# A change to a kernel

A Trainium2 kernel in Tile. Each change is traced through the code before it is run; then its result is given, and at the end why.

## The inputs

From the reference program:

~~~python
kernel_name = 'mk_xattn_seq_d1_seqx_r2_3ba68d'
~~~

The reference program's inputs, by name, type and shape:

~~~text
x: float32 [2, 2048, 512]
ctx_1024: float32 [2, 154, 512]
mask_BxS2_ik0: int32 [2, 154]
L0_xattn_ln0_w: float32 [512]
L0_xattn_ln0_b: float32 [512]
L0_xattn_qkv_w: float32 [1536, 512]
L0_xattn_sa_proj_w: float32 [512, 512]
L0_xattn_ln1_w: float32 [512]
L0_xattn_ln1_b: float32 [512]
L0_xattn_q_w: float32 [512, 512]
L0_xattn_k_w: float32 [512, 512]
L0_xattn_v_w: float32 [512, 512]
L0_xattn_ca_proj_w: float32 [512, 512]
L0_xattn_ln2_w: float32 [512]
L0_xattn_ln2_b: float32 [512]
L0_xattn_fc1_w: float32 [2048, 512]
L0_xattn_fc1_b: float32 [2048]
L0_xattn_fc2_w: float32 [512, 2048]
L0_xattn_fc2_b: float32 [512]
~~~

## The kernel

This version passes the check below. Parts that the changes do not touch are left out, as marked.

~~~python
import itertools
from contextlib import ExitStack
import concourse.bass as bass
import concourse.tile as tile
from concourse import mybir
from concourse._compat import with_exitstack
from concourse.masks import make_identity
F32 = mybir.dt.float32
F32R = mybir.dt.float32r
BF16 = mybir.dt.bfloat16
F16 = mybir.dt.float16
I32 = mybir.dt.int32
AF = mybir.ActivationFunctionType
ALU = mybir.AluOpType
AX = mybir.AxisListType
PSUM = bass.MemoryType.PSUM
P = 128
B, N, DIM = 2, 2048, 512
# ... lines 19 to 24 stand in the diff
BLK = 512
NBLK = N // BLK
TT = BLK // P
BLOCKS = [(b, n) for b in range(B) for n in range(NBLK)]
SCALE = HD ** -0.5
EPS = 1e-5
C1, C2 = 3.0, 11.0 / 128.0
GMAX = 40.0
KROWS = 3 * HD + 1
class Block:
    def __init__(self, ctx, tc, ins, out):
        self.ctx, self.tc, self.nc = ctx, tc, tc.nc
        self.i, self.out = ins, out
        nc = self.nc
        cp = ctx.enter_context(tc.tile_pool(name="const", bufs=1, reuse_waits="tile"))
        self.cp = cp
        self.ident = cp.tile([P, P], F32, name="ident")
        make_identity(nc, self.ident)
        self.nhalf = cp.tile([P, TT], F32, name="nhalf")
# ... lines 44 to 49 left out
    def split_chunk(self, stage, name, w, src, kc, c, n, tag="wst", bufs=None, eng=None,
                    hi_act=False):
        nc = self.nc
        st = stage.tile([P, n], F32, name=f"{name}_st_{kc}_{c}", tag=tag, bufs=bufs)
# ... lines 54 to 65 left out
    def norm(self, wk, xt, tag):
        nc = self.nc
        st = wk.tile([P, TT, 6], F32, f"st{tag}", "lnst")
# ... lines 69 to 80 left out
    def norm_T(self, wk, mm, z, which, tag):
# ... lines 82 to 84 left out
        for kc in range(KC):
# ... lines 86 to 96 left out
            nc.scalar.activation(zf, pt, AF.Identity,
                                 scale=self.lnp[:, 2 * which, kc:kc + 1],
                                 bias=self.lnp[:, 2 * which + 1, kc:kc + 1])
# ... lines 100 to 102 left out
    def split(self, pool, src, shape, tag):
        nc = self.nc
        hi = pool.tile(shape, F32R, name=f"h{tag}", tag="sph")
        lo = pool.tile(shape, F32R, name=f"l{tag}", tag="spl")
        nc.vector.tensor_copy(hi, src)
        nc.gpsimd.tensor_sub(lo, src, hi.bitcast(F32))
        return hi, lo
    def prod(self, pt, stat, mov, kcs=KC, start=True, stop=True):
        nc = self.nc
        k = 0
        for kc in range(kcs):
            for a, b in ((0, 0), (0, 1), (1, 0)):
                nc.tensor.matmul(pt, stat(kc)[a], mov(kc)[b], start=start and k == 0,
                                 stop=stop and k == 3 * kcs - 1)
                k += 1
class Work:
    TAGS = {"xt": 2, "z": 1, "zh": 2, "zl": 2, "g": 4, "gh": 3, "gl": 3}
    def __init__(self, pool, **bufs):
        self.pool, self.bufs = pool, {**self.TAGS, **bufs}
    def tile(self, shape, dtype, name, tag):
        return self.pool.tile(shape, dtype, name=name, tag=tag, bufs=self.bufs.get(tag, 2))
class Later:
    def __init__(self, lag):
        self.lag, self.queue = lag, []
    def add(self, f):
        self.queue.append(f)
        while len(self.queue) > self.lag:
            self.queue.pop(0)()
    def flush(self):
        while self.queue:
            self.queue.pop(0)()
class Fast:
    def __init__(self, ctx, blk):
        self.blk = blk
        tc, nc = blk.tc, blk.nc
        cp = ctx.enter_context(tc.tile_pool(name="fconst", bufs=1, side="right"))
# ... lines 139 to 146 stand in the diff
            for s, c in ((0, C1), (1, C2)):
                nc.gpsimd.memset(self.csq[HD * i:HD * (i + 1), s, i:i + 1], c)
        self.sel = cp.tile([P, 47], F32, name="sel")
        nc.vector.memset(self.sel, 0.0)
        nc.vector.memset(self.sel[:, 15:16], 1.0)
        nc.vector.memset(self.sel[:, 31:32], 1.0)
        self.QS = tc.dram_tile([B, 2, DIM, N], F16, name="QS")
        self.KS = tc.dram_tile([B, 2, DIM, N], F16, name="KS")
        self.G = tc.dram_tile([B, HEADS, N], F16, name="G")
        self.RD = tc.dram_tile([B, HEADS, N], F32, name="RD")
        self.SA = tc.dram_tile([B, HEADS, NBLK, HD, BLK], F32, name="SA")
    def split16(self, pool, pt, scale, n, tag, htag="gh"):
# ... lines 159 to 162 left out
        nc.vector.scalar_tensor_tensor(hl[:, 1, :], pt, scale, hl[:, 0, :], ALU.mult, ALU.subtract)
        nc.gpsimd.tensor_mul(sq, hl[:, 0, :], hl[:, 0, :])
        return hl, sq
    def norms(self, pt, s, sqs):
        for f in range(KC):
            self.blk.nc.tensor.matmul(pt[HD * f:HD * (f + 1), :], self.csq[:, s, :], sqs[f], start=True, stop=True,
                                      tile_position=(0, HD * f))
    def put_norms(self, dst, src):
        for f in range(KC):
            self.blk.nc.sync.dma_start(dst[4 * f:4 * f + 4], src[HD * f:HD * f + 4])
    def project(self, V):
        blk, tc, nc, ins = self.blk, self.blk.tc, self.blk.nc, self.blk.i
        with ExitStack() as es:
            wp = es.enter_context(tc.tile_pool(name="f1w", bufs=1, reuse_waits="tile"))
            sp = es.enter_context(tc.tile_pool(name="f1s", bufs=2, reuse_waits="tile"))
            wk = Work(sp, xt=1, g=3)
            ps = es.enter_context(tc.tile_pool(name="f1p", bufs=6, space=PSUM, reuse_waits="tile"))
            pn = es.enter_context(tc.tile_pool(name="f1n", bufs=1, space=PSUM, reuse_waits="tile"))
            mm = lambda name: ps.tile([P, BLK], F32, name=name, tag="mm")
            blocks = [(b, n) for b in range(B) for n in range(NBLK)]
            zs, xs = {}, {}
            def load(i):
                b, n = blocks[i]
                xs[i] = wk.tile([P, TT, DIM], F32, f"xfa{i}", "xt")
                for tt in range(TT):
                    r = n * BLK + tt * P
                    nc.sync.dma_start(xs[i][:, tt, :], ins["x"][b, r:r + P, :])
            def prep(i):
                zs[i] = blk.norm_T(wk, None if i else mm, blk.norm(wk, xs[i], f"fa{i}"), 0, f"fa{i}")
# ... lines 192 to 200 left out
            for i, (b, n) in enumerate(blocks):
# ... lines 202 to 204 left out
                if n == 0:
                    gq = sp.tile([P, N], F32, name=f"gq{b}", tag="gq", bufs=1)
                    km = sp.tile([P, NBLK + 1], F32, name=f"km{b}", tag="km")
# ... lines 208 to 212 left out
                for s, D in ((0, self.QS), (1, self.KS)):
                    nms.append(pn.tile([P, BLK], F32, name=f"n{t}_{s}", tag=f"n{s}"))
# ... lines 215 to 217 left out
                        pt = ps.tile([P, BLK], F32, name=f"pq{t}_{s}{f}", tag="mm")
# ... lines 219 to 228 left out
                    pt = ps.tile([P, BLK], F32, name=f"pv{t}_{tt}", tag="mm")
# ... lines 230 to 239 left out
                g16 = sp.tile([P, N], F16, name=f"g16{b}", tag="g16", bufs=1)
# ... lines 241 to 245 left out
        K, Q = (pool.tile([KROWS, N], F16, name=f"{o}st{i}") for o in "KQ")
        self.blk.nc.gpsimd.memset(K[3 * HD:, :], 1.0)
        self.st[i] = K, Q
# ... lines 249 to 251 left out
        K, Q = self.st[i % 2]
# ... lines 253 to 258 left out
    def attend(self, V, at):
        blk, tc, nc = self.blk, self.blk.tc, self.blk.nc
        with ExitStack() as es:
            qp = es.enter_context(tc.tile_pool(name="f2q", bufs=1, reuse_waits="tile"))
            sp = es.enter_context(tc.tile_pool(name="f2s", bufs=2, reuse_waits="tile"))
            pss = es.enter_context(tc.tile_pool(name="f2ps", bufs=2, space=PSUM, reuse_waits="tile"))
            psa = es.enter_context(tc.tile_pool(name="f2pa", bufs=1, space=PSUM, reuse_waits="tile"))
            NK, NQ, GRP, RING = N // P, N // 512, 3, 6
            ring = qp.tile([P, RING * NQ, 512], F32, name="ring")
            self.alloc_operands(qp, 1)
            st, sums = {"rest": []}, []
            LAST = B * HEADS - 1
            def bank(name, i):
                return psa.tile([P, 512], F32, name=name, tag=f"bank{i % 2}")
            def weigh(i, k):
                b, h = divmod(i, HEADS)
                r = slice(h * HD, (h + 1) * HD)
                c = (i * NK + k) % RING * NQ
                pk = ring[:, c:c + NQ, :]
                if k == 0:
                    st["av"] = bank(f"av{i}", i)
                    st["d"] = sp.tile([P, NQ, 512], F32, name=f"acc{i}", tag="acc")
                    st["p"] = sp.tile([P, NQ, 512], F32, name=f"accp{i}", tag="accp", bufs=1)
                    st["pd"] = st["pp"] = None
                av = st["av"]
                for q in range(NQ):
                    nc.tensor.matmul(av[32 * q:32 * q + 32, :], V[b][:, k, r], pk[:, q, :],
                                     start=k == 0, stop=k == NK - 1, tile_position=(0, 32 * q))
                w = "p" if k in (1, 3, 5, 8, 10, 12) else "d"
                e = nc.gpsimd if w == "p" else nc.vector
                if i == LAST and k >= NK - 2:
                    st["rest"].append(pk)
                elif st["p" + w] is None:
                    st["p" + w] = pk
                else:
                    e.tensor_add(st[w], st["p" + w], pk)
                    st["p" + w] = st[w]
                if k == NK - 1:
                    ao = sp.tile([P, 512], F32, name=f"ao{i}", tag="ao", bufs=1)
                    nc.vector.tensor_copy(ao, av)
                    nc.sync.dma_start(self.SA[b, h].rearrange("q d c -> (q d) c"), ao)
                    if i < LAST:
                        nc.vector.tensor_add(st["d"], st["d"], st["p"])
                        sums.append((i, [st["d"]]))
                    else:
                        sums.append((i, [st["d"], st["p"]] + st["rest"]))
            def total():
                i, accs = sums.pop(0)
                b, h = divmod(i, HEADS)
                den = bank(f"den{i}", i)
                for j, acc in enumerate(accs):
                    for q in range(NQ):
                        nc.tensor.matmul(den[32 * q:32 * q + 32, :], self.sel[:, 15 - h:47 - h], acc[:, q, :],
                                         start=j == 0, stop=j == len(accs) - 1, tile_position=(0, 32 * q))
                if h == 0:
                    st["den"] = sp.tile([P, 512], F32, name=f"dens{b}", tag="dens", bufs=1)
                    nc.vector.tensor_copy(st["den"], den)
                    return
                nc.vector.tensor_add(st["den"], st["den"], den)
                if h == HEADS - 1:
                    rd = st["den"]
                    nc.vector.reciprocal(rd, rd)
                    for q in range(NQ):
                        (nc.scalar if b else nc.sync).dma_start(self.RD[b, :, q * 512:(q + 1) * 512],
                                                                rd[32 * q:32 * q + HEADS, :])
# ... lines 324 to 333 left out
            for c in range(B * HEADS * NK * NQ):
# ... lines 335 to 343 left out
                if not group:
                    st["s"] = pss.tile([P, GRP, 512], F32, name=f"s{c}", tag="s")
# ... lines 346 to 354 left out
    def load_sa(self, pool, i):
        nc = self.blk.nc
        b, n = divmod(i, NBLK)
        tok = slice(n * BLK, (n + 1) * BLK)
        sa = pool.tile([P, KC, BLK], F32, name=f"sa3_{i}", tag="sa")
        rd = self.f3r.tile([P, KC, BLK], F32, name=f"rd3_{i}", tag="rd")
        for j in range(4):
            js = slice(j * HD, (j + 1) * HD)
            nc.sync.dma_start(sa[js], self.SA[b, j::4, n].rearrange("f d c -> d f c"))
            nc.sync.dma_start(rd[js], self.RD[b, j::4, tok].rearrange("(o f) t -> o f t", o=1)
                              .to_broadcast([HD, KC, BLK]))
        return sa, rd
    def split_sa(self, i, sa, rd):
        nc, sp = self.blk.nc, self.f3r
        ah = sp.tile([P, KC, BLK], F32R, name=f"ah3_{i}", tag="ah")
        al = sp.tile([P, KC, BLK], F32R, name=f"al3_{i}", tag="al")
        for f in range(KC):
            nc.vector.tensor_mul(sa[:, f, :], sa[:, f, :], rd[:, f, :])
            nc.vector.tensor_copy(ah[:, f, :], sa[:, f, :])
            (nc.vector if f % 2 else nc.gpsimd).tensor_sub(al[:, f, :], sa[:, f, :], ah[:, f, :].bitcast(F32))
        return ah, al
    def query(self, wk, banks, W, x1, A):
# ... lines 377 to 383 stand in the diff
                nc.sync.dma_start(X[i], rows(ins["x"], i))
            def proj(i):
                xt, (ah, al) = X[i], A.pop(i)
                for tt in range(TT):
                    pt = mm(f"pb3_{i}{tt}")
                    blk.prod(pt, lambda kc: (ah[:, kc, tt * P:(tt + 1) * P], al[:, kc, tt * P:(tt + 1) * P]),
                             lambda kc: [a[:, kc, :] for a in W["sa"]])
                    nc.vector.tensor_add(xt[:, tt, :], xt[:, tt, :], pt)
                T[i] = blk.norm(wk, xt, f"q3_{i}")
            def turn(i):
                T[i] = blk.norm_T(wk, mm, T[i], 1, f"q3_{i}")
            def queries(i, mm):
                b, n = BLOCKS[i]
                tok = slice(n * BLK, (n + 1) * BLK)
                zh, zl = T.pop(i)
                nm, sqs = banks.tile(f"n3_{i}", "den"), []
# ... lines 400 to 406 stand in the diff
                    pt = mm(f"pq3_{i}{f}")
                    for k in range(0, KC, 2):
                        blk.prod(pt, lambda kc: [w[:, k + kc, f * P:(f + 1) * P] for w in W["q"]],
                                 lambda kc: (zh[:, k + kc, :], zl[:, k + kc, :]), 2, k == 0, k == 2)
                        if k == 0:
                            yield
                    hl, sq = self.split16(sp, pt, SCALE, BLK, f"q3_{i}_{f}")
                    nc.sync.dma_start(self.QS[b, :, f * P:(f + 1) * P, tok].rearrange("s p t -> p s t"), hl)
                    sqs.append(sq)
                    later.add(close if f == KC - 1 else lambda: None)
                    yield
            later = Later(1)
            n = len(BLOCKS)
            load_x(0)
            A[1] = self.load_sa(sp, 1)
            for i in range(n + 2):
                if i + 1 < n:
                    load_x(i + 1)
                if i + 2 < n:
                    A[i + 2] = self.load_sa(sp, i + 2)
                if i < n:
                    proj(i)
                if i + 1 < n:
                    A[i + 1] = self.split_sa(i + 1, *A[i + 1])
                if i < n:
                    nc.sync.dma_start(rows(x1, i), X.pop(i))
                if i - 2 == n - 1:
                    self.load_q2(wk, 0)
# ... lines 435 to 448 stand in the diff
                if 0 <= i - 1 < n:
                    turn(i - 1)
            later.flush()
# ... lines 452 to 468 stand in the diff
                nc.vector.tensor_scalar_mul(dst, dst, -10000.0)
# ... lines 470 to 475 stand in the diff
            HW = DIM // 2
            sqs = []
            for wn, c in (("k", 0), ("k", 1), ("v", 0), ("v", 1)):
                w = blk.alloc_weight(sp, "fkv", KC, HW)
                for kc in range(KC):
                    blk.split_chunk(sp, f"f{wn}{c}", w, ins[f"{wn}_wT"][:, :, c * HW:(c + 1) * HW], kc, 0, HW,
                                    eng=nc.gpsimd)
                for _ in range(12):
# ... lines 484 to 496 stand in the diff
                    pt = bank[0](f"pk2{f}")[:, :B * S2]
                    blk.prod(pt, lambda kc: [a[:, kc, g * P:(g + 1) * P] for a in w],
                             lambda kc: (ch[:, kc, :], cl[:, kc, :]))
                    hl, sq = self.split16(sp, pt, 1.0, B * S2, f"k2{f}")
                    sqs.append(sq)
                    for i in range(4):
                        for s, o in ((0, 0), (1, 1), (0, 2)):
                            nc.sync.dma_start(K2[o * HD:(o + 1) * HD, 4 * f + i, :],
                                              hl[i * HD:(i + 1) * HD, s, :])
                    yield
            nm = bank[0]("nk2")[:, :B * S2]
# ... lines 508 to 522 stand in the diff
        tok = slice(n * BLK, (n + 1) * BLK)
        for half in range(2):
            hs = slice(half * HEADS // 2, (half + 1) * HEADS // 2)
            fs = slice(half * DIM // 2, (half + 1) * DIM // 2)
            q2 = wk.tile([KROWS, HEADS // 2, BLK], F16, f"q4_{i}{half}", ("zh", "z", "zh")[(2 * i + half) % 3])
            for s, at in ((0, 0), (0, 1), (1, 2)):
                nc.sync.dma_start(q2[at * HD:(at + 1) * HD],
# ... lines 530 to 562 stand in the diff
                r = wk.tile([P, BLK], F32, f"r4_{i}", "g")
                nc.vector.reciprocal(r, den)
                rd = rds.pop(i)
                for j in range(4):
                    nc.sync.dma_start(RD2[i, j], r[32 * j:32 * j + KC, :])
# ... lines 568 to 596 stand in the diff
                if half == 0:
                    pb[0] = banks.tile(f"pb4_{i}{tt}", "mm")
                blk.prod(pb[0], lambda kc: (ah[:, 2 * half + kc, tt * P:(tt + 1) * P],
                                            al[:, 2 * half + kc, tt * P:(tt + 1) * P]),
                         lambda kc: [a[:, 2 * half + kc, :] for a in wc], KC // 2, half == 0, half == 1)
                if half == 1:
                    nc.vector.tensor_add(xt[:, tt, :], xt[:, tt, :], pb[0])
                    if tt == TT - 1:
                        nc.sync.dma_start(rows(x2, i), xt)
            wc = blk.alloc_weight(wp, "fca", KC, DIM)
# ... lines 607 to 634 stand in the diff
                    if (i, f) in at:
                        at[i, f]()
            tail()
            for tt in range(TT):
                for half in range(2):
                    proj(n - 1, tt, half)
    def verdict(self):
        blk, tc, nc = self.blk, self.blk.tc, self.blk.nc
        for b in range(B):
            nc.vector.tensor_reduce(self.fl[:, B + b:B + b + 1], self.nq2[:, b, :], AX.X, ALU.max)
        nc.vector.tensor_add(self.fl[:, B:], self.fl[:, B:], self.km2)
        with tc.tile_pool(name="fv", bufs=1) as cp:
            m = cp.tile([P, 1], F32, name="vm")
            nc.vector.tensor_reduce(m, self.fl, AX.X, ALU.max)
            FD = tc.dram_tile([P, 1], F32, name="FD")
            nc.sync.dma_start(FD, m)
            r = cp.tile([1, P], F32, name="vr")
            nc.sync.dma_start(r, FD.rearrange("h o -> o h"))
            v = cp.tile([1, P], F32, name="vv")
# ... lines 654 to 658 left out
def general_attention(blk, x1, tag):
    tc, nc, ins = blk.tc, blk.nc, blk.i
# ... lines 661 to 663 left out
    with ExitStack() as es:
        vp = es.enter_context(tc.tile_pool(name=f"{tag}v", bufs=1, reuse_waits="tile"))
        V = [vp.tile([P, N // P, DIM], F32, name=f"{tag}V{b}") for b in range(B)]
        with ExitStack() as e1:
            wp = e1.enter_context(tc.tile_pool(name=f"{tag}w1", bufs=1, reuse_waits="tile"))
            sp = e1.enter_context(tc.tile_pool(name=f"{tag}s1", bufs=2, reuse_waits="tile"))
            ps = e1.enter_context(tc.tile_pool(name=f"{tag}p1", bufs=4, space=PSUM, reuse_waits="tile"))
            wh, wl = blk.split_weight(wp, sp, f"{tag}qkv", ins["qkv_wT"], KC, 3 * DIM, 512)
            for b in range(B):
                for n in range(NBLK):
                    t = f"{tag}a{b}_{n}"
                    xt = sp.tile([P, TT, DIM], F32, name=f"x{t}", tag="xt")
                    nc.sync.dma_start(xt, ins["x"][b, n * BLK:(n + 1) * BLK, :].rearrange("(t p) d -> p t d", p=P))
                    mm = lambda name: ps.tile([P, BLK], F32, name=name, tag="mm")
                    zh, zl = blk.norm_T(Work(sp), mm, blk.norm(Work(sp), xt, t), 0, t)
                    for f in range(8):
                        pt = ps.tile([P, BLK], F32, name=f"pq{t}_{f}", tag="mm")
# ... lines 681 to 687 left out
                        pt = ps.tile([P, BLK], F32, name=f"pv{t}_{tt}", tag="mm")
# ... lines 689 to 691 left out
        with ExitStack() as e2:
            qp = e2.enter_context(tc.tile_pool(name=f"{tag}q2", bufs=2, reuse_waits="tile"))
            pss = e2.enter_context(tc.tile_pool(name=f"{tag}ps", bufs=1, space=PSUM, reuse_waits="tile"))
            pst = e2.enter_context(tc.tile_pool(name=f"{tag}pt", bufs=2, space=PSUM, reuse_waits="tile"))
            for b in range(B):
                for h in range(HEADS):
# ... lines 698 to 702 left out
                    ot = qp.tile([P, N // P, HD], F32, name=f"o{t}", tag="o")
# ... lines 704 to 728 left out
    with ExitStack() as es:
        wp = es.enter_context(tc.tile_pool(name=f"{tag}w3", bufs=1, reuse_waits="tile"))
        sp = es.enter_context(tc.tile_pool(name=f"{tag}s3", bufs=1, reuse_waits="tile"))
        ps = es.enter_context(tc.tile_pool(name=f"{tag}p3", bufs=4, space=PSUM, reuse_waits="tile"))
        W = {}
        for n in ("sa", "q", "k", "v", "ca"):
            W[n] = blk.split_weight(wp, sp, f"{tag}{n}", ins[f"{n}_wT"], KC, DIM, 512)
        ch, cl = blk.split_weight(wp, sp, f"{tag}c", ins["ctxT"], KC, B * S2, B * S2)
        K2 = wp.tile([P, KC, B * S2], F32, name=f"{tag}K2")
        for f in range(KC):
            pt = ps.tile([P, B * S2], F32, name=f"{tag}pk{f}", tag="mm")
# ... lines 740 to 742 left out
        V2 = wp.tile([KT2, B, 2, DIM], F32, name=f"{tag}V2")
# ... lines 744 to 746 left out
                pt = ps.tile([KT2, DIM], F32, name=f"{tag}pv{b}{j}", tag="mm")
# ... lines 748 to 750 left out
        mi = wp.tile([P, B * S2], mybir.dt.int32, name=f"{tag}mi")
        nc.sync.dma_start(mi, ins["mask"].rearrange("(o b) s -> o (b s)", o=1).to_broadcast([P, B * S2]))
        bias = wp.tile([P, B, S2], F32, name=f"{tag}bias")
# ... lines 754 to 756 left out
        for b in range(B):
            for n in range(NBLK):
                t = f"{tag}c{b}_{n}"
                xt = sp.tile([P, TT, DIM], F32, name=f"x{t}", tag="xt")
# ... lines 761 to 764 left out
                def add_proj(src, w):
                    aT = sp.tile([P, KC, BLK], F32, name=f"aT{t}{w}", tag="aT")
                    for kc in range(KC):
                        pt = ps.tile([P, BLK], F32, name=f"pa{t}{w}{kc}", tag="mm")
# ... lines 769 to 771 left out
                    ah, al = blk.split(sp, aT, [P, KC, BLK], f"{t}{w}")
                    for tt in range(TT):
                        pt = ps.tile([P, DIM], F32, name=f"pb{t}{w}{tt}", tag="mm")
# ... lines 775 to 779 left out
                mm = lambda name: ps.tile([P, BLK], F32, name=name, tag="mm")
                zh, zl = blk.norm_T(wk, mm, blk.norm(wk, xt, t), 1, t)
                q2 = sp.tile([P, KC, BLK], F32, name=f"q2{t}", tag="q2")
                for f in range(KC):
                    pt = ps.tile([P, BLK], F32, name=f"pq{t}{f}", tag="mm")
# ... lines 785 to 787 left out
                ca = sp.tile([P, TT, DIM], F32, name=f"ca{t}", tag="sa")
                for tt in range(TT):
                    for h in range(HEADS):
                        u = f"{t}_{tt}_{h}"
                        r, f = HD * (h % 4), h // 4
                        s = ps.tile([P, S2], F32, name=f"s{u}", tag="mm")
                        nc.tensor.matmul(s, q2[r:r + HD, f, tt * P:(tt + 1) * P],
                                         K2[r:r + HD, f, b * S2:(b + 1) * S2], start=True, stop=True)
                        sb = sp.tile([P, S2], F32, name=f"sb{u}", tag="sb", bufs=2)
                        nc.vector.tensor_add(sb, s, bias[:, b, :])
                        m = sp.tile([P, 4], F32, name=f"m{u}", tag="m", bufs=2)
                        nc.vector.tensor_reduce(m[:, 0:1], sb, AX.X, ALU.max)
                        nc.vector.tensor_scalar_mul(m[:, 1:2], m[:, 0:1], -1.0)
                        p = sp.tile([P, S2], F32, name=f"p{u}", tag="p", bufs=2)
                        nc.scalar.activation(p, sb, AF.Exp, bias=m[:, 1:2], accum_out=m[:, 2:3])
                        nc.vector.reciprocal(m[:, 3:4], m[:, 2:3])
                        pt = ps.tile([KT2, 2, P], F32, name=f"pp{u}", tag="mm")
                        for j in range(2):
                            nc.tensor.transpose(pt[:, j, :], p[:, j * KT2:(j + 1) * KT2], blk.ident)
                        pT = sp.tile([KT2, 2, P], F32, name=f"pT{u}", tag="pT", bufs=2)
                        nc.scalar.copy(pT, pt)
                        o = ps.tile([P, HD], F32, name=f"o{u}", tag="o", bufs=2)
                        for j in range(2):
                            nc.tensor.matmul(o, pT[:, j, :], V2[:, b, j, h * HD:(h + 1) * HD],
                                             start=j == 0, stop=j == 1)
                        nc.vector.tensor_scalar_mul(ca[:, tt, h * HD:(h + 1) * HD], o, m[:, 3:4])
# ... lines 814 to 824 stand in the diff
def rows(a, i):
    b, n = BLOCKS[i]
    return a[b, n * BLK:(n + 1) * BLK, :].rearrange("(t p) d -> p t d", p=P)
class Mlp:
    def __init__(self, blk, wk, early, mm, banks, x, tag):
        self.blk, self.wk, self.mm, self.banks, self.x, self.tag = blk, wk, mm, banks, x, tag
        nc, ins = blk.nc, blk.i
        self.early, self.late = early, None
        self.W, self.T = {}, {}
    def weight(self, pool, j, c):
        blk, t = self.blk, f"{self.tag}w{j}{c}"
        src = blk.i["fc1_wT"][:, :, c * DIM:(c + 1) * DIM] if j == 1 else blk.i["fc2_wT"][:, 4 * c:4 * c + 4, :]
        self.W[j, c] = w = blk.alloc_weight(pool, t, KC, DIM)
        for kc in range(KC):
            blk.split_chunk(self.wk.pool, t, w, src, kc, 0, DIM, "g", 4, blk.nc.gpsimd if j == 1 else None)
    def begin(self):
        blk = self.blk
# ... lines 842 to 846 left out
        blk.nc.sync.dma_start(self.b2, blk.i["fc2_b"].to_broadcast([P, DIM]))
    def load(self, i):
        self.T[i] = xt = self.wk.tile([P, TT, DIM], F32, f"x{self.tag}5_{i}", "xt")
        self.blk.nc.sync.dma_start(xt, rows(self.x, i))
    def prep(self, i):
        xt, t = self.T[i], f"{self.tag}5_{i}"
        z = self.blk.norm(self.wk, xt, t)
        self.T[i] = (xt, self.blk.norm_T(self.wk, None if i > 1 else self.mm, z, 2, t))
        for tt in range(TT):
            self.blk.nc.gpsimd.tensor_add(xt[:, tt, :], xt[:, tt, :], self.b2)
    def steps(self):
        blk, wk, nc, out = self.blk, self.wk, self.blk.nc, self.blk.out
        later = Later(2)
        for i in range(len(BLOCKS)):
            t = f"{self.tag}5_{i}"
            xt, (zh, zl) = self.T.pop(i)
            ot = [self.banks.tile(f"o{t}_{tt}", "s") for tt in range(TT)]
            for f in range(NFT):
                c, fc = divmod(f, 4)
                if i == 0 and fc == 2 and c < 3:
                    self.weight(self.late, 1, c + 1)
                    self.weight(self.late, 2, c + 1)
                w1, w2 = self.W[1, c], self.W[2, c]
                if f == 4 and i + 1 < len(BLOCKS):
                    self.load(i + 1)
                if f == 8 and i + 1 < len(BLOCKS):
                    self.prep(i + 1)
                pt = self.mm(f"ph{t}_{f}")
                blk.prod(pt, lambda kc: [w[:, kc, fc * P:(fc + 1) * P] for w in w1],
                         lambda kc: (zh[:, kc, :], zl[:, kc, :]))
                g = wk.tile([P, BLK], F32, f"g{t}_{f}", "g")
                nc.scalar.activation(g, pt, AF.Gelu, bias=self.b1[:, f:f + 1])
                gh = wk.tile([P, BLK], F32R, f"gh{t}_{f}", "gh")
                gl = wk.tile([P, BLK], F32R, f"gl{t}_{f}", "gl")
                nc.vector.tensor_copy(gh, g)
                nc.vector.tensor_sub(gl, g, gh.bitcast(F32))
                def second(f=f, fc=fc, w2=w2, gh=gh, gl=gl, ot=ot):
                    for tt in range(TT):
# ... lines 885 to 898 left out
def block_kernel(ctx: ExitStack, tc: tile.TileContext, ins, out):
    blk = Block(ctx, tc, ins, out)
    nc = tc.nc
    x1 = tc.dram_tile([B, N, DIM], F32, name="x1")
    x2 = tc.dram_tile([B, N, DIM], F32, name="x2")
    with ExitStack() as left, ExitStack() as right:
        fast = Fast(right, blk)
        pool = lambda es, name, side=None: es.enter_context(
            tc.tile_pool(name=name, bufs=1, side=side, reuse_waits="tile"))
        W = {}
        with ExitStack() as v1, ExitStack() as v0:
            V = [pool(es, f"fv{b}", side).tile([P, N // P, DIM], F32, name=f"V{b}")
                 for b, es, side in ((0, v0, "right"), (1, v1, None))]
            fast.st = {}
            fast.alloc_operands(pool(v1, "f2o"), 0)
            fast.project(V)
            later_w = ExitStack()
            ctx_steps = []
            def weights(bank):
# ... lines 918 to 924 stand in the diff
                        W[n] = blk.split_weight(wp, st, f"f{n}", blk.i[f"{n}_wT"], KC, DIM, DIM, eng=nc.gpsimd)
            now = [None]
            def context(bank):
                now[0] = bank
                if not ctx_steps:
                    ctx_steps.append(fast.context(now))
                next(ctx_steps[0], None)
            def early(bank):
                now[0] = bank
                for _ in ctx_steps[0]:
                    pass
                fast.f3r = pool(later_w, "f3r", "right")
                A[0] = fast.split_sa(0, *fast.load_sa(fast.f3r, 0))
            A = {}
            at = {(HEADS, 4): weights, (2 * HEADS - 6, 0): early}
            for k in range(80):
                at[HEADS + 2 + k // 10, 6 + k % 10] = context
            fast.attend(V, at)
        wk = Work(pool(left, "work"))
        banks = Banks(left.enter_context(tc.tile_pool(name="banks", bufs=1, space=PSUM, reuse_waits="tile")))
        fast.q2 = {}
        first = fast.query(wk, banks, W, x1, A)
        later_w.close()
        m = Mlp(blk, wk, pool(left, "f5w"), banks.cycle("mm"), banks, x2, "f")
        steps = m.steps()
        last = len(BLOCKS) - 1
# ... lines 951 to 958 stand in the diff
        for _ in steps:
            pass
    ok = tc.nc.values_load(fast.ok, min_val=0, max_val=1)
    with tc.If(ok < 1):
        x3 = tc.dram_tile([B, N, DIM], F32, name="x3")
        general_attention(blk, x3, "g")
        with ExitStack() as es:
            pool = lambda name, **k: es.enter_context(tc.tile_pool(name=name, bufs=1, **k))
            banks = Banks(pool("gbanks", space=PSUM))
            m = Mlp(blk, Work(pool("gwork")), pool("g5w"), banks.cycle("mm", "av", "mm", "den"), banks, x3, "g")
            m.begin()
            m.load(0)
            m.prep(0)
            m.late = pool("g6w")
            for _ in m.steps():
                pass
def kernel(**inputs):
# ... lines 976 to 1004 left out
    ins = {n: nc.dram_tensor(f"in_{n}", a.shape, mybir.dt.from_np(a.dtype), kind="ExternalInput").ap()
# ... lines 1006 to 1011 left out
~~~

## The check

Each version is built for the chip and then run in the instruction-level simulator with its race detector on. The run must end, and the outputs must be finite and agree with the reference within bounds. A version can fail by a data race, a semaphore race, a deadlock, NaN or inf, wrong values, a read of memory that it has not written, or a refusal by the build. The simulator fills memory that was never written with NaN and refuses most reads of bytes that still belong to an earlier tile. Tile gives a tile its slot at its first write; tiles of one tag take their slots in the order in which the code first writes them, while other ready work may be reordered; a deadlock over slots is found when the kernel is built.

## Change 1, to the kernel above

~~~diff
--- before.py
+++ after.py
@@ -19,6 +19,7 @@
 HEADS, HD = 16, 32
 S2 = 154
 KT2 = S2 // 2
+REST = S2 - 32
 HIDDEN = 4 * DIM
 KC = DIM // P
 NFT = HIDDEN // P
@@ -139,8 +140,7 @@
         self.fl = cp.tile([P, 2 * B], F32, name="fl")
         self.nq2 = cp.tile([P, B, NBLK], F32, name="nq2")
         self.km2 = cp.tile([P, B], F32, name="km2")
-        self.bias = cp.tile([KT2, B, 2], F32, name="mbias")
-        self.hbias = cp.tile([KT2, B, HEADS, 2], F32, name="hbias")
+        self.bias = cp.tile([P, B, 2], F32, name="mbias")
         self.csq = cp.tile([P, 2, HD], BF16, name="csq")
         nc.vector.memset(self.csq, 0.0)
         for i in range(4):
@@ -377,7 +377,7 @@
         blk, tc, nc, ins = self.blk, self.blk.tc, self.blk.nc, self.blk.i
         with ExitStack() as es:
             sp = es.enter_context(tc.tile_pool(name="f3s", bufs=2, reuse_waits="tile"))
-            mm = banks.cycle("s", "mm", "s", "av", "s", "mm", "s")
+            mm = banks.cycle("s", "mm", "s", "s", "av", "s", "mm")
             T, X = {}, {}
             def load_x(i):
                 X[i] = wk.tile([P, TT, DIM], F32, f"x3_{i}", "xt")
@@ -400,7 +400,7 @@
                 def close():
                     self.norms(nm, 0, sqs)
                     g16 = sp.tile([P, BLK], F16, name=f"g3_{i}", tag="g16")
-                    nc.vector.tensor_scalar_mul(g16, nm, -1.0)
+                    nc.vector.tensor_scalar(g16, nm, self.km2[:, b:b + 1], -1.0, ALU.add, ALU.mult)
                     nc.vector.tensor_reduce(self.nq2[:, b, n:n + 1], nm, AX.X, ALU.max)
                     self.put_norms(self.G[b, :, tok], g16)
                 for f in range(KC):
@@ -435,14 +435,13 @@
                     parts = queries(i - 2, banks.cycle("mm", "av"))
                     for _ in range(4):
                         next(parts)
-                    p3 = wk.tile([P, TT, DIM], F32, "p3_first", "xt")
-                    tags = itertools.chain("g g g g gl gl gl gh".split())
-                    alloc = lambda name: (p3[:KT2, j, :] if name.endswith("2") else
-                                          wk.tile([P, BLK], F32, name, next(tags))[:KT2])
-                    first = []
-                    for j in range(4):
-                        first.append(self.scores(banks, alloc, 0, 0, j))
+                    p01 = wk.tile([P, 2, 2, BLK], F32, "p4_first", "xt")
+                    p2 = wk.tile([P, BLK], F32, "p4_rest", "g")
+                    first, steps = self.scores(banks, lambda name, k: p01[:, k] if k < 2 else p2, 0, 0)
+                    for step in steps:
+                        step()
                         next(parts, None)
+                    next(parts, None)
                 elif 0 <= i - 2:
                     for _ in queries(i - 2, mm):
                         pass
@@ -452,17 +451,20 @@
             return first
     def context(self, bank):
         blk, tc, nc, ins = self.blk, self.blk.tc, self.blk.nc, self.blk.i
-        K2, V2, km, bias = self.K2, self.V2, self.km2, self.bias
+        K2, V2, Vt, km, bias = self.K2, self.V2, self.Vt, self.km2, self.bias
         nc.gpsimd.memset(K2[3 * HD:], 1.0)
+        nc.gpsimd.memset(Vt, 0.0)
         with ExitStack() as e1:
             sp = e1.enter_context(tc.tile_pool(name="f3i", bufs=1, side="right", reuse_waits="tile"))
-            mi = sp.tile([KT2, B, S2], I32, name="mi")
+            mi = sp.tile([P, B, S2], I32, name="mi")
             nc.sync.dma_start(mi.rearrange("p b s -> p (b s)"),
-                              ins["mask"].rearrange("(o b) s -> o (b s)", o=1).to_broadcast([KT2, B * S2]))
-            mk = sp.tile([KT2, B, 2], I32, name="mk")
-            nc.sync.dma_start(mk, ins["mask"].rearrange("b (j p) -> p b j", p=KT2))
-            mf = sp.tile([KT2, B, S2], F32, name="mf")
-            mx = sp.tile([KT2, B], F32, name="mx")
+                              ins["mask"].rearrange("(o b) s -> o (b s)", o=1).to_broadcast([P, B * S2]))
+            mk = sp.tile([P, B, 2], I32, name="mk")
+            nc.sync.dma_start(mk[:, :, 0], ins["mask"][:, :P].rearrange("b p -> p b"))
+            for j in range(4):
+                nc.sync.dma_start(mk[HD * j:HD * (j + 1), :, 1], ins["mask"][:, REST:].rearrange("b p -> p b"))
+            mf = sp.tile([P, B, S2], F32, name="mf")
+            mx = sp.tile([P, B], F32, name="mx")
             for dst, src in ((mf, mi), (bias, mk)):
                 nc.vector.tensor_copy(dst, src)
                 nc.vector.tensor_scalar(dst, dst, -1.0, 1.0, ALU.mult, ALU.add)
@@ -470,6 +472,8 @@
             nc.vector.tensor_reduce(mx, mf, AX.X, ALU.max)
             for b in range(B):
                 nc.vector.tensor_scalar_sub(bias[:, b, :], bias[:, b, :], mx[:, b:b + 1])
+            for j in range(4):
+                nc.gpsimd.memset(bias[HD * j:HD * j + P - REST, :, 1], -30000.0)
             ch, cl = blk.split_weight(sp, sp, "fc", ins["ctxT"], KC, B * S2, B * S2)
             for _ in range(3):
                 yield
@@ -484,13 +488,22 @@
                     yield
                 if wn == "v":
                     for b in range(B):
-                        for j in range(2):
-                            o = b * S2 + j * KT2
-                            pt = bank[0](f"pv2{b}{j}{c}")[:KT2, :HW]
-                            blk.prod(pt, lambda kc: (ch[:, kc, o:o + KT2], cl[:, kc, o:o + KT2]),
-                                     lambda kc: [a[:, kc, :] for a in w])
-                            nc.vector.tensor_copy(V2[:, b, j, c * HW:(c + 1) * HW], pt)
-                            yield
+                        o = b * S2
+                        pt = bank[0](f"pv2{b}{c}")[:, :HW]
+                        blk.prod(pt, lambda kc: (ch[:, kc, o:o + P], cl[:, kc, o:o + P]),
+                                 lambda kc: [a[:, kc, :] for a in w])
+                        nc.vector.tensor_copy(V2[:, b, c * HW:(c + 1) * HW], pt)
+                        yield
+                        four = lambda a: (a[:, o + REST:o + S2].rearrange("p (r k) -> p r k", r=1)
+                                          .to_broadcast([P, 4, HD]))
+                        pt = bank[0](f"pvt{b}{c}")[:, :HW]
+                        blk.prod(pt, lambda kc: (four(ch[:, kc, :]), four(cl[:, kc, :])),
+                                 lambda kc: [a[:, kc, :] for a in w])
+                        for j in range(4):
+                            js = slice(HD * j, HD * (j + 1))
+                            nc.vector.tensor_copy(Vt[js, b, 2 * c:2 * c + 2, js],
+                                                  pt[js].rearrange("p (f c) -> p f c", c=P)[:, :, js])
+                        yield
                     continue
                 for g in range(KC // 2):
                     f = c * KC // 2 + g
@@ -508,15 +521,6 @@
             self.norms(nm, 1, sqs)
             for b in range(B):
                 nc.vector.tensor_reduce(km[:, b:b + 1], nm[:, b * S2:(b + 1) * S2], AX.X, ALU.max)
-            KD = tc.dram_tile([B, HEADS], F32, name="KD")
-            self.put_norms(KD.rearrange("b h -> h b"), km)
-            kb = sp.tile([KT2, B, HEADS], F32, name="kb")
-            nc.sync.dma_start(kb.rearrange("p b h -> p (b h)"),
-                              KD.rearrange("(o b) h -> o (b h)", o=1).to_broadcast([KT2, B * HEADS]))
-            for b in range(B):
-                for j in range(2):
-                    nc.vector.tensor_scalar(self.hbias[:, b, :, j], kb[:, b, :], -1.0, bias[:, b, j:j + 1],
-                                            ALU.mult, ALU.add)
     def load_q2(self, wk, i):
         nc = self.blk.nc
         b, n = BLOCKS[i]
@@ -530,33 +534,42 @@
                                   self.QS[b, s, fs, tok].rearrange("(h d) t -> d h t", d=HD))
             nc.sync.dma_start(q2[3 * HD:], self.G[b, hs, tok].rearrange("(o h) t -> o h t", o=1))
             self.q2[i, half] = q2
-    def scores(self, banks, alloc, i, f, j):
-        nc, b, h = self.blk.nc, BLOCKS[i][0], 4 * f + j
-        u = f"4_{i}_{h}"
-        p = [alloc(f"p{u}{k}") for k in range(3)]
-        for k in range(2):
-            o = b * S2 + k * KT2
-            s = banks.tile(f"s{u}{k}", "s")[:KT2]
-            nc.tensor.matmul(s, self.K2[:, h, o:o + KT2], self.q2[i, f // 2][:, h % 8, :], start=True, stop=True)
-            nc.scalar.activation(p[k], s, AF.Exp, bias=self.hbias[:, b, h, k:k + 1])
-        (nc.vector if j % 2 else nc.gpsimd).tensor_add(p[2], p[0], p[1])
-        return p
+    def scores(self, banks, alloc, i, f):
+        nc, b = self.blk.nc, BLOCKS[i][0]
+        u = f"4_{i}{f}"
+        q2 = self.q2[i, f // 2]
+        p = [alloc(f"p{u}{k}", k) for k in range(3)]
+        def first(k):
+            s = banks.pair(f"s{u}{k}")
+            for j in range(2):
+                h = 4 * f + 2 * k + j
+                nc.tensor.matmul(s[:, j, :], self.K2[:, h, b * S2:b * S2 + P], q2[:, h % 8, :], start=True, stop=True)
+            nc.scalar.activation(p[k], s, AF.Exp, bias=self.bias[:, b, 0:1])
+        def rest():
+            s = banks.tile(f"st{u}", "mm")
+            for j in range(4):
+                h = 4 * f + j
+                nc.tensor.matmul(s[HD * j:HD * (j + 1), :], self.K2[:, h, b * S2 + REST:(b + 1) * S2], q2[:, h % 8, :],
+                                 start=True, stop=True, tile_position=(0, HD * j))
+            nc.scalar.activation(p[2], s, AF.Exp, bias=self.bias[:, b, 1:2])
+        return p, [lambda: first(0), lambda: first(1), rest]
     def cross(self, wk, banks, x1, x2, first, at, tail):
         blk, tc, nc, ins = self.blk, self.blk.tc, self.blk.nc, self.blk.i
-        K2, V2, bias = self.K2, self.V2, self.bias
+        V2, Vt = self.V2, self.Vt
         RD2 = tc.dram_tile([B * NBLK, 4, KC, BLK], F32, name="RD2")
         with ExitStack() as es:
             wp = es.enter_context(tc.tile_pool(name="f4w", bufs=1, side="right", reuse_waits="tile"))
             sp = es.enter_context(tc.tile_pool(name="f4s", bufs=1, side="right", reuse_waits="tile"))
-            A, rds = {}, {}
-            def scores(i, f, j):
-                return self.scores(banks, lambda name: sp.tile([KT2, BLK], F32, name=name, tag="p", bufs=21), i, f, j)
+            A, rds, cas = {}, {}, {}
+            def alloc(name, k):
+                shape = [P, 2, BLK] if k < 2 else [P, BLK]
+                return sp.tile(shape, F32, name=name, tag=f"p{k // 2}", bufs=6 if k < 2 else 3)
             def total(i, f, pp):
                 if f == 0:
-                    A[i] = banks.tile(f"den4_{i}", "den"), []
-                den, cas = A[i]
+                    A[i] = banks.tile(f"den4_{i}", "den")
+                den = A[i]
                 for j in range(4):
-                    nc.tensor.matmul(den[HD * j:HD * (j + 1), :], self.sel[:KT2, 15 - f:47 - f], pp[j][2],
+                    nc.tensor.matmul(den[HD * j:HD * (j + 1), :], self.sel[:, 15 - f:47 - f], pp[j // 2][:, j % 2, :],
                                      start=f == 0, stop=f == KC - 1, tile_position=(0, HD * j))
                 if f < KC - 1:
                     return
@@ -568,29 +581,36 @@
                 for j in range(4):
                     nc.sync.dma_start(rd[j * HD:(j + 1) * HD], RD2[i, j].rearrange("(o f) t -> o f t", o=1)
                                       .to_broadcast([HD, KC, BLK]))
-                A[i] = rd, cas
+                A[i] = rd
             def weigh(i, f, pp, k):
                 b, n = BLOCKS[i]
                 if k == 0:
+                    if f == 0:
+                        cas[i] = []
                     av[0] = banks.tile(f"av4_{i}{f}", "av")
-                for j in range(4):
-                    h = 4 * f + j
-                    nc.tensor.matmul(av[0][HD * j:HD * (j + 1), :], V2[:, b, k, h * HD:(h + 1) * HD],
-                                     pp[j][k], start=k == 0, stop=k == 1, tile_position=(0, HD * j))
-                if k == 1:
-                    ca = wk.tile([P, BLK], F32, f"ca4_{i}{f}", ("gh", "gl")[f % 2])
-                    nc.vector.tensor_copy(ca, av[0])
-                    A[i][1].append(ca)
+                    for j in range(4):
+                        h = 4 * f + j
+                        js = slice(HD * j, HD * (j + 1))
+                        nc.tensor.matmul(av[0][js], V2[:, b, h * HD:(h + 1) * HD], pp[j // 2][:, j % 2, :],
+                                         start=True, stop=False, tile_position=(0, HD * j))
+                    for j in range(4):
+                        js, p = slice(HD * j, HD * (j + 1)), pp[j // 2]
+                        (nc.vector if j % 2 else nc.gpsimd).tensor_add(p[js, j % 2, :], p[js, j % 2, :], pp[2][js])
+                    return
+                nc.tensor.matmul(av[0], Vt[:, b, f, :], pp[2], start=False, stop=True)
+                ca = wk.tile([P, BLK], F32, f"ca4_{i}{f}", ("gh", "gl")[f % 2])
+                nc.vector.tensor_copy(ca, av[0])
+                cas[i].append(ca)
             def normal(i):
-                rd, cas = A.pop(i)
+                rd, ca = A.pop(i), cas.pop(i)
                 ah = wk.tile([P, KC, BLK], F32R, f"ah4_{i}", "zl")
                 al = sp.tile([P, KC, BLK], F32R, name=f"al4_{i}", tag="al")
                 xt = sp.tile([P, TT, DIM], F32, name=f"x4_{i}", tag="x4")
                 nc.sync.dma_start(xt, rows(x1, i))
                 for f in range(KC):
-                    nc.vector.tensor_mul(cas[f], cas[f], rd[:, f, :])
-                    nc.vector.tensor_copy(ah[:, f, :], cas[f])
-                    nc.gpsimd.tensor_sub(al[:, f, :], cas[f], ah[:, f, :].bitcast(F32))
+                    nc.vector.tensor_mul(ca[f], ca[f], rd[:, f, :])
+                    nc.vector.tensor_copy(ah[:, f, :], ca[f])
+                    nc.gpsimd.tensor_sub(al[:, f, :], ca[f], ah[:, f, :].bitcast(F32))
                 X[i] = ah, al, xt
             def proj(i, tt, half):
                 ah, al, xt = X[i]
@@ -607,28 +627,31 @@
             for kc in range(KC):
                 blk.split_chunk(wk.pool, "fca", wc, ins["ca_wT"], kc, 0, DIM, "g", 4)
             n = len(BLOCKS)
-            X, av, pb, prev = {}, [None], [None], None
+            X, av, pb, groups = {}, [None], [None], [None, None]
             for i in range(n + 1):
-                for f in range(KC if i < n else 2):
+                for f in range(KC if i < n else 3):
                     slots = [[] for _ in range(4)]
+                    old, prev = groups
                     if prev:
-                        slots[0].append(lambda a=prev: total(*a))
-                        slots[1].append(lambda a=prev: weigh(*a, 0))
-                        slots[2].append(lambda a=prev: weigh(*a, 1))
-                    for k, tt, j, half in ((i - 1, 0, 2, 0), (i - 1, 0, 3, 1), (i - 1, 1, 0, 0), (i - 1, 1, 3, 1),
-                                           (i - 2, 2, 0, 0), (i - 2, 2, 3, 1), (i - 2, 3, 0, 0), (i - 2, 3, 1, 1)):
-                        if f == (tt + 2) % KC and k >= 0:
-                            slots[j].append(lambda a=(k, tt, half): proj(*a))
-                    pp = []
+                        slots[0].append(lambda a=prev: weigh(*a, 0))
+                        slots[1].append(lambda a=prev: weigh(*a, 1))
+                    if old:
+                        slots[2].append(lambda a=old: total(*a))
+                    for tt in range(TT):
+                        k = i - (1 if tt == 0 else 2)
+                        if f == (tt + 3) % KC and k >= 0:
+                            slots[1].append(lambda a=(k, tt, 0): proj(*a))
+                            slots[3].append(lambda a=(k, tt, 1): proj(*a))
+                    pp, steps = None, []
+                    if i < n:
+                        pp, steps = self.scores(banks, alloc, i, f) if i or f else (first, [])
                     for j in range(4):
-                        if i < n:
-                            pp.append(scores(i, f, j) if i or f else first[j])
-                        for p in slots[j]:
+                        for p in steps[j:j + 1] + slots[j]:
                             p()
-                    prev = (i, f, pp) if i < n else None
-                    if f == 1 and i > 0:
+                    groups = [prev, (i, f, pp) if i < n else None]
+                    if f == 2 and i > 0:
                         normal(i - 1)
-                    if f == 1 and i < n:
+                    if f == 2 and i < n:
                         rds[i] = wk.tile([P, KC, BLK], F32, f"rd4_{i}", "xt")
                     if f == 1 and i + 1 < n:
                         self.load_q2(wk, i + 1)
@@ -814,11 +837,20 @@
                 add_proj(ca, "ca")
                 nc.sync.dma_start(rows(x1), xt)
 class Banks:
-    TAGS = {"s": 4, "mm": 2, "av": 1, "den": 1}
+    TAGS = {"mm": 2, "av": 1, "den": 1}
     def __init__(self, pool):
-        self.pool = pool
+        self.pool, self.half = pool, None
+    def pair(self, name):
+        return self.pool.tile([P, 2, BLK], F32, name=name, tag="s", bufs=2)
     def tile(self, name, tag):
-        return self.pool.tile([P, BLK], F32, name=name, tag=tag, bufs=self.TAGS[tag])
+        if tag != "s":
+            return self.pool.tile([P, BLK], F32, name=name, tag=tag, bufs=self.TAGS[tag])
+        if self.half is None:
+            pair = self.pair(name)
+            self.half = pair[:, 1, :]
+            return pair[:, 0, :]
+        half, self.half = self.half, None
+        return half
     def cycle(self, *tags):
         turn = itertools.cycle(tags)
         return lambda name: self.tile(name, next(turn))
@@ -918,7 +950,8 @@
                 v0.close()
                 kp = pool(right, "fk2", "right")
                 fast.K2 = kp.tile([KROWS, HEADS, B * S2], F16, name="K2st")
-                fast.V2 = kp.tile([KT2, B, 2, DIM], F32, name="V2")
+                fast.V2 = kp.tile([P, B, DIM], F32, name="V2")
+                fast.Vt = kp.tile([P, B, KC, P], F32, name="Vt")
                 wp = pool(later_w, "f3w", "right")
                 with tc.tile_pool(name="f3t", bufs=2, side="right", reuse_waits="tile") as st:
                     for n in ("sa", "q"):
@@ -951,8 +984,8 @@
         def tail():
             for _ in range(2):
                 next(steps)
-        fast.cross(wk, banks, x1, x2, first, {(last - 2, 2): m.begin, (last, 1): lambda: m.load(0),
-                                       (last, 2): lambda: m.prep(0)}, tail)
+        fast.cross(wk, banks, x1, x2, first, {(last - 2, 2): m.begin, (last, 2): lambda: m.load(0),
+                                       (last, 3): lambda: m.prep(0)}, tail)
         fast.verdict()
         right.close()
         m.late, m.mm = pool(left, "f6w"), banks.cycle("mm", "av", "mm", "den")
~~~

### Trace

1. Hunks in order.
- `REST = 122`.
- `bias` becomes [P, B, 2]; `hbias` goes.
- `query`'s `mm` cycle becomes `"s","mm","s","s","av","s","mm"`.
- `g16` now includes `km2`.
- First scores: `p01` on tag `xt`, `p2` on tag `g`.
- `context`: mask tiles on 128 partitions, memset of masked duplicates, new `V2`/`Vt` products, and the `KD`/`kb` round trip removed.
- `scores`: two paired banks plus a `rest` bank on `mm`.
- `cross`: tags `p0` (6) and `p1` (3), in-place sums, totals one group later, moved `proj`/`normal`.
- `Banks`: tag `s` becomes 2 tiles of two banks, and `tile(…, "s")` hands out halves through `self.half`.
- `V2` is [P, B, DIM], and `Vt` is added.
- `m.load(0)` and `m.prep(0)` move one `f` later.

2. Is the mask bias right? Tokens 122..153 sit in each quadrant. The memset covers rows `HD*j : HD*j+6`, that is tokens 122..127, which the first 128 already hold. They get -30000, and `Exp` gives 0. `bias` is copied, scaled and shifted on VectorE before the GpSimd memset; both touch the same tile, so Tile orders them.

3. Does dropping `hbias` lose the key norm? `norms` puts head 4f+i on row 32f+i for both `km2` and `nm`, so `tensor_scalar(g16, nm, self.km2[:, b:b+1], -1.0, ALU.add, ALU.mult)` yields -(nq+nk) on matching rows. K2's row of ones adds it to every score. `early` exhausts `context` before `query` reads `km2`.

4. `Vt`: `pt[js]` viewed as [32, 2, 128] and cut at `js` gives head 4f+j at `f = 2c + f'`; the target `Vt[js, b, 2*c:2*c+2, js]` matches. Everything off the block diagonal is the 0.0 of `nc.gpsimd.memset(Vt, 0.0)`. The stationary operand from `four` repeats 32 columns with step 0 along free dimensions; partitions still come from dim 0. Whether the builder takes that view is not settled by the Trainium skill.

5. Accumulation in `av`: four `start=True` column tiles set bits in all four quadrants over 512 columns; the full `start=False` matmul then adds. The PSUM page of the Trainium skill has bits cleared per bank and quadrant, so these four do not clear each other. Afterwards `p[js, j%2] += pp[2][js]` gives 128+32 terms per head for `total`. Both operands start in the same quadrant. The WAR on `p` is between tiles that Tile tracks.

6. Schedule of `cross`. Group (0,0) is `first`; at (0,1) it is weighed; at (0,2) totalled. Live groups: old, prev and current, so 6 `p0` tiles and 3 `p1` tiles suffice, since the group before old was totalled an iteration earlier. A middle trip: `total(3,3)` runs at (4,1), `rds[3]` was made at (3,2), `normal(3)` at (4,2), `proj(3,0)` at (4,3), `proj(3,1..3)` at (5,0..2). Last: i=8 runs f=0,1,2 for `weigh(7,3)`, `total(7,3)` and `normal(7)`, then the closing loop projects block 7. `ca` tiles: at most 3 `gh` and 3 `gl` before `normal` frees them.

7. Space: `p` drops from 21×2 KiB to 6×4+3×2 = 30 KiB; `V2` plus `Vt` is 4+4 KiB against 8 KiB before. PSUM: 2×2+2+1+1 = 8 banks, exactly full. `m.load(0)` at (7,2) comes after `normal(6)`; `xt` holds `rd4_6` and x5_0, and `rd4_7` is first written at (8,1). That order has room.

8. Does `self.half` come out even when `query` ends? A leftover half would be given to whoever next asks for `"s"`. Calls to `query`'s `mm`: `proj` makes 4 per block, 8 blocks, 32. `turn` passes `mm` to `norm_T`; its `for kc in range(KC)` activates one `pt` per kc, so 4 per block, 32 (the `pt` line itself is left out). `queries(i - 2, mm)` runs for blocks 0..6 with one `mm` per f, 28; block 7 takes `banks.cycle("mm", "av")`. Total 92.

9. 92 = 13×7 + 1. Each round has four `"s"`, so 52, and the 92nd call is position 0, `"s"` again: 53. The last call is `turn(7)` at i=8, kc=3. It opens pair 27, takes `pair[:, 0, :]`, and leaves `self.half = pair[:, 1, :]`.

10. Who uses that half? `scores` calls `banks.pair` directly and ignores `self.half`; `proj` uses `"mm"`, the others `"av"` and `"den"`. `Mlp` has cycles without `"s"`. The next `"s"` request is `ot = [self.banks.tile(f"o{t}_{tt}", "s") for tt in range(TT)]` at i=0. There o0 is the old half of pair 27, o1 and o2 are both halves of pair E, and o3 is the first half of pair F.

11. Is pair 27's slot still held? A tile's release depends on all its accessors, and o0 is an accessor, so pair 27 keeps one of two `s` slots from i=8 of `query` to the evacuation of o0. `cross` can still run, with every score pair passing through the remaining slot: each pair is written, read by `Exp` and released. No stop there.

12. In `Mlp.steps`, pair E takes the second slot. Pair F needs a third at its first write, the f=0 matmul into o3. Neither pair 27 nor E is freed before o0..o2 have all of f=0..15, since `ot` is made once per block and fed by `second` for every f.

13. Can reordering let o0 finish without o3? `gh` and `gl` have 3 slots. `second` loops over all four tt (its inner matmul lines are left out), so gh of f=0 is not released until o3 has read it. gh of f=3 then finds no slot, and o0 cannot reach f=15. F waits for pair 27, pair 27 for o0's end, and that for gh, which waits for F. The cycle closes on every order.

14. The fallback branch builds a new `Banks` with `half = None` and takes 4 per block, even, so it is unaffected.

15. Weighing: the arithmetic of the new scores, sums and delayed totals holds where printed; the step-0 stationary view is a lesser open point. The odd count of 53 leaves a pair split across phases, making four `o` tiles need three pairs with two slots. A slot deadlock, found at the build, is the expected first failure; the one hidden count it rests on is four `mm` calls per `norm_T`.

Verdict before the run: it deadlocks (chance of passing: 12 in 100).

### Result

The version was refused by the build.

~~~text
AssertionError: matmul: the stationary operand (lhsT) lowers to [[1232, 128], [0, 4], [1, 32]], which must be a [K, M] pattern with exactly one free dimension (got 3 dims including the partition dim); slice or rearrange lhsT so its free dims merge (the compiler back end: "RHS AP can only have one free dimension")
  line 339, in attend: at[i, k](lambda name: bank(name, i + 1))
  line 964, in context: next(ctx_steps[0], None)
  line 500, in context: blk.prod(pt, lambda kc: (four(ch[:, kc, :]), four(cl[:, kc, :])),
  line 116, in prod: nc.tensor.matmul(pt, stat(kc)[a], mov(kc)[b], start=start and k == 0,
~~~

## Trying a fix

The build refuses the stationary operand of the `pvt` product at line 500. In [[1232, 128], [0, 4], [1, 32]], 1232 is the partition row KC * B * S2 = 4 * 308; [0, 4] is the repeat made by `to_broadcast([P, 4, HD])`, and [1, 32] is tokens 122 to 153. Steps 0 and 1 cannot merge into one free dimension. Step 4 left this view open. The change's `four` lambda set it off. The repair can supply 128 adjacent columns: two F32R tiles filled by quadrant copies keep the full-width product and need no column-tiled F32R matmul. No other printed stationary operand repeats. Steps 9 to 13 also name a half pair that outlives `query`; dropping it lets the Mlp open two whole pairs.

~~~diff
--- before.py
+++ after.py
@@ -495,8 +495,11 @@
                         nc.vector.tensor_copy(V2[:, b, c * HW:(c + 1) * HW], pt)
                         yield
-                        four = lambda a: (a[:, o + REST:o + S2].rearrange("p (r k) -> p r k", r=1)
-                                          .to_broadcast([P, 4, HD]))
+                        reps = [sp.tile([P, KC, P], F32R, name=f"rt{k}{b}{c}", tag=f"rt{k}") for k in range(2)]
+                        for rep, a in zip(reps, (ch, cl)):
+                            for j in range(4):
+                                nc.vector.tensor_copy(rep[:, :, HD * j:HD * (j + 1)],
+                                                      a[:, :, o + REST:o + S2].bitcast(F32))
                         pt = bank[0](f"pvt{b}{c}")[:, :HW]
-                        blk.prod(pt, lambda kc: (four(ch[:, kc, :]), four(cl[:, kc, :])),
+                        blk.prod(pt, lambda kc: [a[:, kc, :] for a in reps],
                                  lambda kc: [a[:, kc, :] for a in w])
                         for j in range(4):
@@ -978,4 +981,5 @@
         fast.q2 = {}
         first = fast.query(wk, banks, W, x1, A)
+        banks.half = None
         later_w.close()
         m = Mlp(blk, wk, pool(left, "f5w"), banks.cycle("mm"), banks, x2, "f")
~~~

Each stationary slice is now 128 adjacent columns, one free dimension, with the same values. The copies add 4 KiB per partition to `f3i`. The later `f3r` holds four 8 KiB tiles over the same pools, so that likely fits, though left-out helper tiles make the total uncertain. With the half dropped, four `o` tiles take exactly two pairs. The remaining risk is a fault further on in the new `cross` schedule or its PSUM accumulation, which the build had not reached. Chance of passing: 66 in 100.

The patched version passed the check.

The run confirms that the patched version builds and passes the check; it was not run on a chip. The patch cures the refusal and keeps the full-width `Vt` product, at the price of 4 KiB per partition and eight copies per product. Those copies fill groups of 32 columns on all 128 partitions; they are not copies of partition quadrants. `banks.half = None` was not tested alone and rests on step 8's guess at the left-out `norm_T` lines; `query` could clear the half itself after `later.flush()`.

## Why change 1 failed

The rule that decides the case comes from the message: a stationary operand needs exactly one free dimension, and a repeat of step 0 in front of a run of step 1 leaves two. Before the change the product for `V2` took `ch[:, kc, o:o + KT2]`, adjacent columns of one row, so nothing had to merge.

On a chip. The build refuses this version, so no program exists and nothing reaches a chip.

The trace in hindsight. Step 4 stopped short. It saw "step 0 along free dimensions", then left open "Whether the builder takes that view", and step 15 ranked it "a lesser open point". The shape was printed: `to_broadcast([P, 4, HD])` gives [128, 4, 32]. The matmul call in `context` is refused while the kernel is traced, and scheduling is done only while exiting the `TileContext`, so this refusal is met first. Step 15 was therefore false in calling the slot deadlock "the expected first failure", and the verdict "it deadlocks" named the wrong failure.

Steps 8 to 14 argue for a second fault, an odd 53 requests for `"s"`. The counts 32 + 32 + 28 = 92 and 13·4 + 1 = 53 hold if `norm_T` calls `mm` once per `kc`, which is not printed. That deadlock was never seen: the build stopped earlier, and the patched version drops any leftover half before `Mlp`, so its pass fits the suspicion without proving it. Step 11's claim that `cross` can run through one remaining slot was not tested either, since in the patched version no `o` tile holds the old pair.

To carry over. When a change feeds a matmul a broadcast or rearranged stationary operand, write out its lowered [step, count] pairs and check that the free dimensions merge into one; a step-0 repeat in front of a step-1 run does not when both counts are above one.
